# Buffer reuse in the mean-aggregation phase and the running-sum carry in the attention-heads phase of a four-layer GNN kernel

A Trainium2 kernel in raw Bass, reviewed for correctness before it was run.

## The reference

~~~python
import numpy as np
import jax
import jax.numpy as jnp
def _softmax(x, axis=-1):
    return jax.nn.softmax(x, axis=axis)
def _gelu(x):
    return jax.nn.gelu(x, approximate=True)
def _silu(x):
    return jax.nn.silu(x)
def _sigmoid(x):
    return jax.nn.sigmoid(x)
def _layernorm(x, axis=-1, eps=1e-05):
    m = jnp.mean(x, axis=axis, keepdims=True)
    v = jnp.var(x, axis=axis, keepdims=True)
    return (x - m) / jnp.sqrt(v + eps)
def _scatter_add(tgt, idx, src, axis=0):
    return tgt.at[idx].add(src)
def _segment_sum(src, seg, n):
    return jax.ops.segment_sum(src, seg, n)
kernel_name = 'mk_gnn_resnorm_d4_gnn_r32_e98fc3'
def setup_inputs(seed: int=0):
    np.random.seed(seed)
    _w = jnp.asarray
    def _rec_inputs():
        import jax
        import jax.numpy as jnp
        _gk = jax.random.key(seed)
        x = -0.000202 + 1 * jax.random.normal(jax.random.fold_in(_gk, 1), (50000, 128), jnp.float32)
        src = jax.random.randint(jax.random.fold_in(_gk, 2), (25000,), 0, 50000, jnp.int32)
        dst = jax.random.randint(jax.random.fold_in(_gk, 3), (25000,), 0, 50000, jnp.int32)
        _o = jnp.argsort(dst, stable=True)
        src = src[_o]
        dst = dst[_o]
        edge_weight = jax.random.uniform(jax.random.fold_in(_gk, 13), (25000,), jnp.float32, 0.0, 1)
        return (x, src, dst, edge_weight)
    x, src, dst, edge_weight = _rec_inputs()
    def _L0_gnn_setup():
        import jax, jax.numpy as jnp
        import numpy as np
        N_NODES = 50000
        N_EDGES = 25000
        HID = 128
        key = jax.random.key(seed)
        ks = jax.random.split(key, 10)
        s_msg = 1.0 / np.sqrt(2 * HID + 1)
        s_u1 = 1.0 / np.sqrt(2 * HID)
        s_u2 = 1.0 / np.sqrt(HID)
        return {'z': jax.random.normal(ks[0], (N_NODES, HID), dtype=jnp.float32), 'edge_weight': jax.random.uniform(ks[1], (N_EDGES,), dtype=jnp.float32), 'edge_src': jax.random.randint(ks[2], (N_EDGES,), 0, N_NODES), 'edge_dst': jax.random.randint(ks[3], (N_EDGES,), 0, N_NODES), 'Wm': jax.random.normal(ks[4], (2 * HID + 1, HID), dtype=jnp.float32) * s_msg, 'bm': jax.random.normal(ks[5], (HID,), dtype=jnp.float32) * s_msg, 'W1': jax.random.normal(ks[6], (2 * HID, HID), dtype=jnp.float32) * s_u1, 'b1': jax.random.normal(ks[7], (HID,), dtype=jnp.float32) * s_u1, 'W2': jax.random.normal(ks[8], (HID, HID), dtype=jnp.float32) * s_u2, 'b2': jax.random.normal(ks[9], (HID,), dtype=jnp.float32) * s_u2}
    _L0_gnn_all = _L0_gnn_setup()
    _L0_gnn_in = {k: v for k, v in _L0_gnn_all.items() if k in ('Wm', 'bm', 'W1', 'b1', 'W2', 'b2')}
    del _L0_gnn_all
    def _L1_gnn_setup():
        import jax, jax.numpy as jnp
        import numpy as np
        N_NODES = 50000
        N_EDGES = 25000
        DIM = 128
        N_LAYERS = 3
        NEG_SLOPE = 0.2
        key = jax.random.key(seed)
        ks = jax.random.split(key, 6)
        scale = 1.0 / np.sqrt(DIM)
        return {'node_features': jax.random.normal(ks[0], (N_NODES, DIM), dtype=jnp.float32), 'edge_index': jax.random.randint(ks[1], (2, N_EDGES), 0, N_NODES, dtype=jnp.int64), 'W_src': jax.random.normal(ks[2], (N_LAYERS, DIM, DIM), dtype=jnp.float32) * scale, 'W_dst': jax.random.normal(ks[3], (N_LAYERS, DIM, DIM), dtype=jnp.float32) * scale, 'att': jax.random.normal(ks[4], (N_LAYERS, DIM), dtype=jnp.float32) * scale, 'bias': jnp.zeros((N_LAYERS, DIM), dtype=jnp.float32)}
    _L1_gnn_all = _L1_gnn_setup()
    _L1_gnn_in = {k: v for k, v in _L1_gnn_all.items() if k in ('W_src', 'W_dst', 'att', 'bias')}
    del _L1_gnn_all
    def _L2_gnn_setup():
        import jax, jax.numpy as jnp
        import numpy as np
        N_NODES = 3125
        N_EDGES = 50000
        C_IN = 128
        C_OUT = 128
        key = jax.random.key(seed)
        k1, k2, k3, k4, k5 = jax.random.split(key, 5)
        x = jax.random.normal(k1, (N_NODES, C_IN), dtype=jnp.float32)
        edge_src = jax.random.randint(k2, (N_EDGES,), 0, N_NODES, dtype=jnp.int32)
        edge_dst = jax.random.randint(k3, (N_EDGES,), 0, N_NODES, dtype=jnp.int32)
        weight = jax.random.normal(k4, (C_OUT, 2 * C_IN), dtype=jnp.float32) * 0.05
        bias = jax.random.normal(k5, (C_OUT,), dtype=jnp.float32) * 0.05
        return {'x': x, 'edge_src': edge_src, 'edge_dst': edge_dst, 'weight': weight, 'bias': bias}
    _L2_gnn_all = _L2_gnn_setup()
    _L2_gnn_in = {k: v for k, v in _L2_gnn_all.items() if k in ('weight', 'bias')}
    del _L2_gnn_all
    def _L3_gnn_setup():
        import jax, jax.numpy as jnp
        import numpy as np
        NEG_SLOPE = 0.2
        def gat_conv(x, src, dst, n, W, att_src, att_dst, bias, concat):
            H, C = att_src.shape
            xp = (x @ W).reshape(n, H, C)
            a_src = jnp.einsum('nhc,hc->nh', xp, att_src)
            a_dst = jnp.einsum('nhc,hc->nh', xp, att_dst)
            e = jax.nn.leaky_relu(a_src[src] + a_dst[dst], NEG_SLOPE)
            m = jax.ops.segment_max(e, dst, num_segments=n)
            ex = jnp.exp(e - m[dst])
            s = jax.ops.segment_sum(ex, dst, num_segments=n)
            alpha = ex / s[dst]
            out = jax.ops.segment_sum(xp[src] * alpha[:, :, None], dst, num_segments=n)
            out = out.reshape(n, H * C) if concat else out.mean(axis=1)
            return out + bias
        key = jax.random.key(seed)
        ks = jax.random.split(key, 16)
        N, E, D, H = (3125, 50000, 128, 4)
        HID, OUT = (128, 128)
        C = HID // H
        x = jax.random.normal(ks[0], (N, D), dtype=jnp.float32)
        edge_index = jax.random.randint(ks[1], (2, E), 0, N, dtype=jnp.int32)
        g = lambda k, shp: jax.random.normal(k, shp, dtype=jnp.float32) * 0.1
        return {'x': x, 'edge_index': edge_index, 'W1': g(ks[2], (D, H * C)), 'as1': g(ks[3], (H, C)), 'ad1': g(ks[4], (H, C)), 'b1': jnp.zeros((H * C,), jnp.float32), 'W2': g(ks[5], (HID, H * C)), 'as2': g(ks[6], (H, C)), 'ad2': g(ks[7], (H, C)), 'b2': jnp.zeros((H * C,), jnp.float32), 'W3': g(ks[8], (HID, H * OUT)), 'as3': g(ks[9], (H, OUT)), 'ad3': g(ks[10], (H, OUT)), 'b3': jnp.zeros((OUT,), jnp.float32)}
    _L3_gnn_all = _L3_gnn_setup()
    _L3_gnn_in = {k: v for k, v in _L3_gnn_all.items() if k in ('W1', 'as1', 'ad1', 'b1', 'W2', 'as2', 'ad2', 'b2', 'W3', 'as3', 'ad3', 'b3')}
    del _L3_gnn_all
    return {'x': x, 'src': src, 'dst': dst, 'edge_weight': edge_weight, 'L0_gnn_Wm': _L0_gnn_in['Wm'], 'L0_gnn_bm': _L0_gnn_in['bm'], 'L0_gnn_W1': _L0_gnn_in['W1'], 'L0_gnn_b1': _L0_gnn_in['b1'], 'L0_gnn_W2': _L0_gnn_in['W2'], 'L0_gnn_b2': _L0_gnn_in['b2'], 'L1_gnn_W_src': _L1_gnn_in['W_src'], 'L1_gnn_W_dst': _L1_gnn_in['W_dst'], 'L1_gnn_att': _L1_gnn_in['att'], 'L1_gnn_bias': _L1_gnn_in['bias'], 'L2_gnn_weight': _L2_gnn_in['weight'], 'L2_gnn_bias': _L2_gnn_in['bias'], 'L3_gnn_W1': _L3_gnn_in['W1'], 'L3_gnn_as1': _L3_gnn_in['as1'], 'L3_gnn_ad1': _L3_gnn_in['ad1'], 'L3_gnn_b1': _L3_gnn_in['b1'], 'L3_gnn_W2': _L3_gnn_in['W2'], 'L3_gnn_as2': _L3_gnn_in['as2'], 'L3_gnn_ad2': _L3_gnn_in['ad2'], 'L3_gnn_b2': _L3_gnn_in['b2'], 'L3_gnn_W3': _L3_gnn_in['W3'], 'L3_gnn_as3': _L3_gnn_in['as3'], 'L3_gnn_ad3': _L3_gnn_in['ad3'], 'L3_gnn_b3': _L3_gnn_in['b3']}
def reference(x, src, dst, edge_weight, L0_gnn_Wm, L0_gnn_bm, L0_gnn_W1, L0_gnn_b1, L0_gnn_W2, L0_gnn_b2, L1_gnn_W_src, L1_gnn_W_dst, L1_gnn_att, L1_gnn_bias, L2_gnn_weight, L2_gnn_bias, L3_gnn_W1, L3_gnn_as1, L3_gnn_ad1, L3_gnn_b1, L3_gnn_W2, L3_gnn_as2, L3_gnn_ad2, L3_gnn_b2, L3_gnn_W3, L3_gnn_as3, L3_gnn_ad3, L3_gnn_b3):
    import jax
    import jax.numpy as jnp
    def _L0_gnn_ref(z, edge_weight, edge_src, edge_dst, Wm, bm, W1, b1, W2, b2):
        import jax, jax.numpy as jnp
        import numpy as np
        N_NODES = 50000
        N_EDGES = 25000
        HID = 128
        n, H = z.shape
        Wd, Ws, ww = (Wm[:H], Wm[H:2 * H], Wm[2 * H])
        msgs = z[edge_dst] @ Wd + z[edge_src] @ Ws + edge_weight[:, None] * ww[None, :] + bm
        agg = jax.ops.segment_max(msgs, edge_dst, num_segments=n)
        deg = jax.ops.segment_sum(jnp.ones_like(edge_weight), edge_dst, num_segments=n)
        agg = jnp.where(deg[:, None] > 0, agg, jnp.zeros((), dtype=z.dtype))
        W1a, W1b = (W1[:H], W1[H:])
        hidden = jax.nn.relu(z @ W1a + agg @ W1b + b1)
        return hidden @ W2 + b2
    def _L1_gnn_ref(node_features, edge_index, W_src, W_dst, att, bias):
        import jax, jax.numpy as jnp
        import numpy as np
        N_NODES = 50000
        N_EDGES = 25000
        DIM = 128
        N_LAYERS = 3
        NEG_SLOPE = 0.2
        N = node_features.shape[0]
        loops = jnp.arange(N, dtype=edge_index.dtype)
        ei = jnp.concatenate([edge_index, jnp.stack([loops, loops])], axis=1)
        src, dst = (ei[0], ei[1])
        x = node_features
        for l in range(W_src.shape[0]):
            xs = x @ W_src[l]
            xd = x @ W_dst[l]
            h = jax.nn.leaky_relu(xs[src] + xd[dst], negative_slope=NEG_SLOPE)
            e = h @ att[l]
            m = jax.ops.segment_max(e, dst, num_segments=N)
            a = jnp.exp(e - m[dst])
            s = jax.ops.segment_sum(a, dst, num_segments=N)
            alpha = a / (s[dst] + 1e-16)
            out = jax.ops.segment_sum(alpha[:, None] * xs[src], dst, num_segments=N) + bias[l]
            x = jax.nn.relu(out)
        return x
    def _L2_gnn_ref(x, edge_src, edge_dst, weight, bias):
        import jax, jax.numpy as jnp
        import numpy as np
        N_NODES = 3125
        N_EDGES = 50000
        C_IN = 128
        C_OUT = 128
        n = x.shape[0]
        agg = jax.ops.segment_sum(x[edge_src], edge_dst, num_segments=n)
        deg = jax.ops.segment_sum(jnp.ones_like(edge_dst, dtype=x.dtype), edge_dst, num_segments=n)
        inv_w = jnp.where(deg > 0, 1.0 / jnp.maximum(deg, 1.0), 0.0)
        h = agg * inv_w[:, None]
        h = jnp.concatenate([h, x], axis=-1)
        return h @ weight.T + bias
    def _L3_gnn_ref(x, edge_index, W1, as1, ad1, b1, W2, as2, ad2, b2, W3, as3, ad3, b3):
        import jax, jax.numpy as jnp
        import numpy as np
        NEG_SLOPE = 0.2
        def gat_conv(x, src, dst, n, W, att_src, att_dst, bias, concat):
            H, C = att_src.shape
            xp = (x @ W).reshape(n, H, C)
            a_src = jnp.einsum('nhc,hc->nh', xp, att_src)
            a_dst = jnp.einsum('nhc,hc->nh', xp, att_dst)
            e = jax.nn.leaky_relu(a_src[src] + a_dst[dst], NEG_SLOPE)
            m = jax.ops.segment_max(e, dst, num_segments=n)
            ex = jnp.exp(e - m[dst])
            s = jax.ops.segment_sum(ex, dst, num_segments=n)
            alpha = ex / s[dst]
            out = jax.ops.segment_sum(xp[src] * alpha[:, :, None], dst, num_segments=n)
            out = out.reshape(n, H * C) if concat else out.mean(axis=1)
            return out + bias
        n = x.shape[0]
        loops = jnp.arange(n, dtype=edge_index.dtype)
        src = jnp.concatenate([edge_index[0], loops])
        dst = jnp.concatenate([edge_index[1], loops])
        h = jax.nn.relu(gat_conv(x, src, dst, n, W1, as1, ad1, b1, True))
        h = jax.nn.relu(gat_conv(h, src, dst, n, W2, as2, ad2, b2, True))
        return gat_conv(h, src, dst, n, W3, as3, ad3, b3, False)
    edge_index = jnp.stack([src, dst])
    x = _layernorm(x + _L0_gnn_ref(x, edge_weight, src, dst, L0_gnn_Wm, L0_gnn_bm, L0_gnn_W1, L0_gnn_b1, L0_gnn_W2, L0_gnn_b2), axis=-1)
    x = _layernorm(x + _L1_gnn_ref(x, edge_index, L1_gnn_W_src, L1_gnn_W_dst, L1_gnn_att, L1_gnn_bias), axis=-1)
    x = _layernorm(x + _L2_gnn_ref(x, src, dst, L2_gnn_weight, L2_gnn_bias), axis=-1)
    x = _layernorm(x + _L3_gnn_ref(x, edge_index, L3_gnn_W1, L3_gnn_as1, L3_gnn_ad1, L3_gnn_b1, L3_gnn_W2, L3_gnn_as2, L3_gnn_ad2, L3_gnn_b2, L3_gnn_W3, L3_gnn_as3, L3_gnn_ad3, L3_gnn_b3), axis=-1)
    return x
_drawn_inputs = setup_inputs
def setup_inputs(seed=0):
    import zlib
    import numpy as np
    out = dict(_drawn_inputs(seed))
    spreads = {'L1_gnn_bias': (0.0, 0.1),
     'L3_gnn_b1': (0.0, 0.1),
     'L3_gnn_b2': (0.0, 0.1),
     'L3_gnn_b3': (0.0, 0.1)}
    factors = {'edge_weight': 8.0,
     'L0_gnn_bm': 3.269,
     'L1_gnn_W_dst': 8.0,
     'L1_gnn_att': 3.686,
     'L3_gnn_as1': 3.778,
     'L3_gnn_ad1': 8.0,
     'L3_gnn_as2': 8.0,
     'L3_gnn_ad2': 8.0,
     'L3_gnn_as3': 8.0,
     'L3_gnn_ad3': 8.0}
    for name, (base, spread) in spreads.items():
        noise = np.random.default_rng([zlib.crc32(name.encode()), seed]).standard_normal(out[name].shape)
        drawn = base * np.exp(spread * noise) if base else spread * noise
        out[name] = jnp.asarray(drawn.astype(out[name].dtype))
    for name, factor in factors.items():
        out[name] = (out[name] * factor).astype(out[name].dtype)
    return out
~~~

## The kernel before

This version passed the check below.

Parts that the change does not touch are left out, as marked.

~~~python
import concourse.bass as bass
from concourse import mybir
from contextlib import ExitStack
F32 = mybir.dt.float32
I32 = mybir.dt.int32
U8 = mybir.dt.uint8
BF16 = mybir.dt.bfloat16
ALU = mybir.AluOpType
ACT = mybir.ActivationFunctionType
P = 128
N, E = 50000, 25000
CH = 512
TILES = CH // P
DL, EL = 5, 5
NCH = -(-N // (CH * DL)) * DL
ECH = -(-E // (CH * EL)) * EL
NP, EP = NCH * CH, ECH * CH
DIT, EIT = NCH // DL, ECH // EL
NT = EP // P
RP = NT // 2
TAB = NP + EP
HEADS = 4
PARTS = 3
EPS = 1e-5
SLOPE = 0.2
FAR = float(1 << 20)
NEG = -3.0e38
CREDIT = 2 * EL
ENGINES = 5
DEBUG = ()
# ... lines 31 to 42 left out
DENSE_STEPS = [step.split(":") for step in (
    "tensor:t0:8 scalar:f0:9 tensor:m0:12 scalar:f1:9 tensor:r0:15 vector:y0:13 "
    "vector:st0:15 vector:var0:10 scalar:sd0:6 vector:rs0:8 vector:out0:17 sync:z:0 "
    "tensor:t1:8 scalar:f0b:9 tensor:r1:13 sync:stored:0 scalar:xs0:10 tensor:t2:8 scalar:f1b:9 tensor:r2:13 scalar:xs1:10 sync:xs0:0 "
    "tensor:t3:8 scalar:f0c:9 tensor:r3:13 scalar:xs2:10 sync:xs1:0 vector:ya:13 vector:y1:13 sync:xs2:0 "
    "vector:st1:15 vector:var1:10 scalar:sd1:6 vector:rs1:8 vector:out1:17 sync:x4:0 "
# ... lines 49 to 52 left out
DENSE_ROUND = 589
# ... lines 54 to 62 left out
def build(nc, a, out, dbg):
    ctx = ExitStack()
    with ctx:
        def sb(name, shape, dt=F32):
            return ctx.enter_context(nc.sbuf_tensor(name, shape, dt))
        def sem(name):
            return ctx.enter_context(nc.semaphore(name))
        def dram(name, shape, dt=F32):
            kind = "ExternalOutput" if name in dbg else "Internal"
            return nc.dram_tensor(name, shape, dt, kind=kind).ap()
        node_row = dram("node_row", [NP, 1], I32)
        table = [None] + [dram(f"table{i}", [TAB, P]) for i in range(1, 8)]
        own = {0: dram("own0", [EP, P]), 1: dram("own1", [EP, P]), 5: dram("own5", [EP, P])}
        staged = dram("staged", [EP, P])
# ... lines 77 to 81 left out
        G, H, A, B = [lane_buffers(EP + i * EL * CH, EL) for i in range(4)]
# ... lines 83 to 90 left out
        one = sb("one", [1, 1])
        gather_row = sb("gather_row", [P, NT], I32)
        src_col = sb("src_col", [P, NT], I32)
        dst_col = sb("dst_col", [P, NT], I32)
        last_row = sb("last_row", [P, NT], I32)
        idx = [sb(f"idx{l}", [P, TILES], I32) for l in range(EL)]
        idx2 = [sb(f"idx2{l}", [P, TILES], I32) for l in range(EL)]
        shared = sb("shared", [P, EL * CH])
# ... lines 99 to 121 left out
        rs = sb("rs", [P, EL, TILES])
        carry = sb("carry", [P, HEADS])
        eps = sb("eps", [P, 1])
        root = sb("root", [P, 1])
        score_rows = [shared[0:2 * HEADS, l * CH:(l + 1) * CH] for l in range(EL)]
        names_r = "cont contb contz contbz pre suf end".split()
        R = {nm: sb("r_" + nm, [RP, 2 * P]) for nm in names_r}
        frow = sb("frow", [1, 2 * NT])
        erow = sb("erow", [1, 2 * NT + 2])
        ccol = sb("ccol", [RP, 4])
        def tmp(i):
            return work[0:RP, EP + i * 2 * P:EP + (i + 1) * 2 * P]
        T = {nm: tmp(i) for i, nm in enumerate("e s d f b t m w c u di dm".split())}
        bank = [ctx.enter_context(nc.psum_tensor(f"bank{i}", [P, CH], F32)) for i in range(8)]
        def stages(text):
            return {nm: Stage(sem(nm)) for nm in text.split()}
        all_stages = []
        def stage_set(prefix, text):
            got = {nm: Stage(sem(prefix + nm)) for nm in text.split()}
            all_stages.extend(got.values())
            return got
        D = {}
        for engine in ("tensor", "scalar", "vector", "sync"):
            names_ = [name for eng, name, _ in DENSE_STEPS if eng == engine]
            if engine == "sync":
                names_ = ["stored"]
            lane_sems_ = [sem(f"dense_{engine}{l}") for l in range(DL)]
            D.update({nm: Pass(lane_sems_, i, len(names_)) for i, nm in enumerate(names_)})
        LNS = stage_set("sn_", "st var sd rs out")
        E0 = stage_set("e_", "gT a hT s m neg scan h r last")
        GA = stage_set("g_", "idx pre a self b la lb e row stored")
        LA = stage_set("l_", "idx gT a e row stored")
        CA = stage_set("c_", "g h t v relu r rows state last stored")
        CM = stage_set("m_", "idx g t v c last")
        C3 = stage_set("h_", "g h sum t v carry z")
        TL = stage_set("t_", "o y xt x r g state idx")
        s_spread = sem("spread")
        s_phase = sem("phase")
        s_pool = sem("pool_settled")
        s_dve = sem("vector_settled")
        s_w = sem("weights")
        s_const = sem("const")
        s_set, s_setp, s_seta = sem("setup_vector"), sem("setup_tensor"), sem("setup_scalar")
        s_mask, s_map = sem("mask"), sem("map")
        s_vs, s_ts, s_as, s_ds = sem("seg_vector"), sem("seg_tensor"), sem("seg_scalar"), sem("seg_load")
        def lane_sems(name, lanes):
            return [sem(f"{name}{l}") for l in range(lanes)]
        s_z = lane_sems("z_loaded", DL)
        s_zo = lane_sems("dense_store", DL)
        s_in = lane_sems("load", EL)
        s_in2 = lane_sems("load_own", EL)
        s_ew = lane_sems("edge_weights", EL)
        s_ga = lane_sems("gathered", EL)
        s_gb = lane_sems("gathered_dst", EL)
        s_mk = lane_sems("mask_load", 2)
        s_out = lane_sems("scattered", EL)
        s_dsc, s_sc, s_sc2, s_gr = sem("pool_step"), sem("map_scattered"), sem("map_gathered"), sem("gather_rows")
        s_sync = sem("sync_step")
# ... lines 180 to 198 left out
        def settle(eng, s):
            eng.sem_inc(s, 1)
        def transpose4(src, dst, **kw):
            for j in range(TILES):
# ... lines 203 to 225 left out
        MB = EP // 10
# ... lines 227 to 271 left out
        SETUP = "blk0 blk1 mats turned lin fused last node rowmask frow".split()
# ... lines 273 to 279 left out
        def setup_vector(dve):
            v = nc.vector
            link = chain(dve, s_dve)
            dve.sem_inc(s_mask, CREDIT)
            for stage in all_stages:
                dve.sem_inc(stage.sem, CREDIT)
            for l in range(EL):
                dve.sem_inc(s_st[l], 16)
            for nm in ("t0", "f0", "y0", "stored"):
                for l in range(DL):
                    dve.sem_inc(D[nm].sems[l], D[nm].per_round)
            for l in range(DL):
                dve.sem_inc(s_zo[l], 16)
            link(v.memset(same[:, EP:EP + 1], 0))
            link(v.memset(one[:, :], 1.0))
# ... lines 295 to 302 left out
            link(v.tensor_tensor(lastf, dst_col[:, :], nxt_col, ALU.not_equal))
            link(v.scalar_tensor_tensor(tcol, dst_col[:, :], FAR, lastf, ALU.subtract, ALU.mult))
            link(v.tensor_scalar(last_row[:, :], tcol, FAR, None, ALU.add))
            v.tensor_copy(tcol[:, 0:1], tcol[:, 1:2]).then_inc(s_map, 1)
# ... lines 307 to 522 left out
        def dense_scalar(act):
# ... lines 524 to 527 left out
            def step(name, it, l):
                if name in moves:
                    ready, buf, bias = moves[name]
                    D[ready].wait(act, it, l)
                    if name == "xs0":
                        D["stored"].wait(act, it, l)
                    if bias:
                        ins = nc.scalar.activation(d[buf][l], bank[l][:, :], ACT.Relu, bias=c[bias][:, :])
# ... lines 536 to 579 left out
        def dense_vector(dve):
            v = nc.vector
            normed = ["x1", "x4", "x5", "xo"]
            def step(name, it, l):
# ... lines 584 to 611 left out
                else:
                    n = int(name[3:])
                    D[f"rs{n}"].wait(dve, it, l)
                    if n == 1:
                        D["stored"].wait(dve, it, l)
                    for j in range(TILES):
                        ins = v.tensor_scalar(d[normed[n]][l][:, j * P:(j + 1) * P], y[:, j * P:(j + 1) * P],
                                              mv[:, l, j, 0:1], rs[:, l, j:j + 1], ALU.subtract, ALU.mult)
                ins.then_inc(D[name].sems[l], 1)
            dense_rounds(dve, "vector", step)
        def gather4(pool, stage, cols, use, it, i2, par, source, free, into=None):
            for l in range(EL):
                n = num(use, it, l)
# ... lines 625 to 643 left out
        def put_state(dve, src, it, l, signal):
            e0 = at(it, l)
            nc.vector.scalar_tensor_tensor(state[:, bass.ds(e0, CH)], spread_mask(e0), 0.0, src,
                                           ALU.is_equal, ALU.mult).then_inc(signal.sem, 1)
        TAILS = [dict(bias="b2", res=own[0], base=0, keep=(own[1], 0), mat="gS0", to=table[1]),
                 dict(bias=None, res=own[1], base=0, keep=(table[4], NP), mat=None, to=None),
                 dict(bias="l2", res=table[4], base=NP, keep=(own[5], 0), mat="V1", to=table[5]),
                 dict(bias="b3", res=own[5], base=0, keep=None, mat=None, to=None)]
        MAT_USE = {0: 0, 2: 1}
        STEPS = {0: dict(bias="gb0", mat="gS1", to=table[2]), 1: dict(bias="gb1", mat="gS2", to=table[3]),
                 2: dict(bias="gb2"), 3: dict(bias="vb1", mat="V2", to=table[6]), 4: dict(bias="vb2", mat=None, to=table[7])}
        STEP_USE = {0: 0, 1: 1, 3: 2, 4: 3}
        ORDER = [("first", 0), ("weights", 0)]
# ... lines 657 to 671 left out
        def rows_free(sp, phase, k, it, l):
            sp.wait_ge(s_st[l], landed("store", phase, k, it) - 16 * dmas("store", phase, k))
            settle(sp, s_sync)
        def rows_out(eng, phase, it, l):
            eng.wait_ge(s_in2[l], landed("load_own", phase, 0, it))
        def stores_landed(sp, phase, k):
            for l in range(EL):
                sp.wait_ge(s_st[l], landed("store", phase, k, EIT - 1))
        def tail_vector(dve, k, it, into, feat, new):
            for l in range(EL):
                wait_chunk(dve, TL["o"], num(k, it, l))
# ... lines 683 to 685 left out
                if l == EL - 1:
                    last, use = {0: (E0, 0), 1: (CA, 2), 2: (CM, 0)}[k]
                    wait_chunk(dve, last["last"], use * EIT + it)
                nc.vector.tensor_tensor(into[l], bank[l][:, :], H[l], ALU.add).then_inc(TL["y"].sem, 1)
            norm_vector(dve, LNS, EL, it * EL + k * ECH, lambda l: TL["y"].done(num(k, it, l)), TL["y"].sem, into, new)
            for l in range(EL if k in MAT_USE else 0):
                wait_chunk(dve, TL["x"], num(k, it, l))
                put_state(dve, feat[l], it, l, TL["state"])
        def tail_scalar(act, k, it, feat, rows_to):
            norm_scalar(act, LNS, EL, it * EL + k * ECH)
            for l in range(EL if k < 3 else 0):
                wait_chunk(act, TL["xt"], num(k, it, l))
                to = feat[l] if feat else state[:, bass.ds(at(it, l), CH)]
                nc.scalar.activation(to, bank[l][:, :], ACT.Copy).then_inc(TL["x"].sem, 1)
            for l in range(EL if k in MAT_USE else 0):
                wait_chunk(act, TL["r"], num(MAT_USE[k], it, l))
                nc.scalar.activation(rows_to[l], bank[l][:, :], ACT.Copy).then_inc(TL["g"].sem, 1)
        def tail_tensor(pe, k, it, feat, new):
            for l in range(EL):
                wait_chunk(pe, LNS["out"], num(k, it, l))
                transpose4(new[l], bank[l]).then_inc(TL["xt"].sem, 1)
            for l in range(EL if k in MAT_USE else 0):
                wait_chunk(pe, TL["x"], num(k, it, l))
                rows4(feat[l], mats[TAILS[k]["mat"]], bank[l]).then_inc(TL["r"].sem, 1)
        def tail_sync(sp, k, it, new, rows_from):
            tl = TAILS[k]
            for l in range(EL):
# ... lines 713 to 720 left out
        TAIL_PHASE = [("first", 0), ("combine", 2), ("mean", 0), ("heads", 0)]
# ... lines 722 to 771 left out
        def first_scalar(act, use):
            with act.Fori(0, EIT) as it:
                for l in range(EL):
                    wait_chunk(act, E0["gT"], num(0, it, l))
                    wait_chunk(act, TL["state"], num(0, it, l) - EL)
                    nc.scalar.activation(A[l], bank[l][:, :], ACT.Copy).then_inc(E0["a"].sem, 1)
                for l in range(EL):
                    wait_chunk(act, E0["hT"], num(0, it, l))
# ... lines 780 to 785 left out
        def first_vector(dve, use):
            v = nc.vector
            v.memset(carry[:, 0:1], NEG).then_inc(s_cz, 1)
            dve.wait_ge(s_cz, 1)
            with dve.Fori(0, EIT) as it:
# ... lines 791 to 794 left out
                for l in range(EL):
# ... lines 796 to 803 left out
                    v.tensor_tensor_scan(B[l], G[l], bank[l][:, :], B[l - 1][:, CH - 1:CH] if l else carry[:, 0:1],
                                         ALU.add, ALU.max).then_inc(E0["scan"].sem, 1)
                wait_chunk(dve, E0["scan"], num(0, it, EL - 1))
                v.tensor_copy(carry[:, 0:1], B[EL - 1][:, CH - 1:CH]).then_inc(E0["last"].sem, 1)
                tail_vector(dve, 0, it, B, A, B)
        PIECE = EL * CH
        def spread_runs(dve, use):
            for i in reversed(range(EIT)):
# ... lines 812 to 816 left out
                dve.wait_ge(s_spread, dve_step + 1)
                nc.vector.tensor_copy(carry[:, 0:1], piece[:, 0:1]).then_inc(s_spread, 1)
                dve.wait_ge(s_spread, dve_step + 2)
        def spread_done(eng, use):
# ... lines 821 to 864 left out
        def scores2_scalar(act, k):
            with act.Fori(0, EIT // 2) as i2:
                for par in range(2):
                    it = i2 * 2 + par
                    for l in range(EL):
                        wait_chunk(act, GA["pre"], num(k, it, l))
                        nc.scalar.activation(A[l], bank[l][:, :], ACT.Copy).then_inc(GA["a"].sem, 1)
                    for l in range(EL):
                        wait_chunk(act, GA["self"], num(k, it, l))
                        nc.scalar.activation(B[l], bank[l][:, :], ACT.Copy).then_inc(GA["b"].sem, 1)
                    for l in range(EL):
                        wait_chunk(act, GA["stored"], num(k, it, l) - EL)
                        wait_chunk(act, GA["e"], num(k, it, l))
                        nc.scalar.activation(score_rows[l][0:1, :], bank[l][0:1, :], ACT.Copy).then_inc(GA["row"].sem, 1)
        def scores2_vector(dve, k):
            spread_runs(dve, k)
# ... lines 881 to 921 left out
        def scores4_scalar(act, k):
            with act.Fori(0, EIT // 2) as i2:
                for par in range(2):
                    it = i2 * 2 + par
                    for l in range(EL):
                        wait_chunk(act, LA["gT"], num(k, it, l))
                        nc.scalar.activation(A[l], bank[l][:, :], ACT.Copy).then_inc(LA["a"].sem, 1)
                    for l in range(EL):
                        wait_chunk(act, LA["stored"], num(k, it, l) - EL)
                        wait_chunk(act, LA["e"], num(k, it, l))
                        nc.scalar.activation(score_rows[l], bank[l][0:2 * HEADS, :], ACT.Copy)\
# ... lines 933 to 936 left out
        CALLS = [(MEAN, 0, 0)] + [(GAT2, k, 0) for k in range(3)] + [(GAT, k, h) for k in range(3) for h in range(HEADS)]
        TOP = "mf mb mef meb mcar m1 m2 m3 m4 m5 dm".split()
        SUM = "sf sb sef seb scar s1 s2 s3 s4 s5 s6".split()
        VSTEPS = {MEAN: ["w"] + SUM + ["mx", "rec", "alc"],
                  GAT2: TOP + SUM + ["s7", "rec", "al", "as1", "as2", "alc", "asc"],
                  GAT: ["le", "ls", "d"] + TOP + SUM + ["s7", "rec", "al", "as1", "as2", "alc", "asc"]}
        TSTEPS = {MEAN: ["srow", "scol", "tr"]}
# ... lines 944 to 989 left out
        def weights_vector(dve, u):
            v = nc.vector
            for call in calls_of(u):
# ... lines 993 to 1034 left out
                if kind == MEAN:
# ... lines 1036 to 1039 left out
                    continue
                link("s7", v.scalar_tensor_tensor(T["t"], T["t"], 1e-16 if kind == GAT2 else 0.0, T["c"], ALU.add, ALU.add))
                link("rec", v.reciprocal(T["u"], T["t"]))
                link("al", v.tensor_tensor(T["t"], T["w"], T["u"], ALU.mult))
                link("as1", v.tensor_tensor(T["u"], T["c"], T["u"], ALU.mult))
                link("as2", v.tensor_tensor(T["u"], T["u"], R["end"][:, :], ALU.mult))
                dve.wait_ge(s_ts, step(TSTEPS, call, "tr"))
                al_to, as_to = (alpha[:, 0:NT], aself[:, 0:NT]) if kind == GAT2 else (alpha4[:, :, h], aself4[:, :, h])
# ... lines 1048 to 1059 left out
        COMBINES = [(table[1], 1), (table[2], 1), (table[3], 1), (table[5], HEADS), (table[6], HEADS)]
        def combine_sync(sp, k):
# ... lines 1062 to 1071 left out
            def body(it, more):
# ... lines 1073 to 1079 left out
                if k == 2:
                    tail_sync(sp, 1, it, A, None)
                else:
                    for l in range(EL):
# ... lines 1084 to 1086 left out
                for l in range(EL):
                    sp.wait_ge(s_st[l], landed("store", "combine", k, it))
                    sp.sem_inc(CA["stored"].sem, 1)
            load(0, None)
            with sp.Fori(0, EIT - 1) as it:
                body(it, True)
            body(EIT - 1, False)
        def combine_pool(pool, k):
            heads = COMBINES[k][1]
            with pool.Fori(0, EIT) as it:
                for l in range(EL):
                    pool.wait_ge(s_in2[l], landed("load_own", "combine", k, it) - (16 if k == 2 else 0))
                    settle(pool, s_dsc)
                    nc.gpsimd.tensor_tensor(split(H[l], heads), split(H[l], heads), weight_ap(aself, it, l, heads), ALU.mult)\
                      .then_inc(CA["h"].sem, 1)
        def combine_vector(dve, k):
            v = nc.vector
            heads = COMBINES[k][1]
            v.memset(carry[:, 0:1], 0.0).then_inc(s_cz, 1)
            cz[0] += 1
            dve.wait_ge(s_cz, cz[0])
            with dve.Fori(0, EIT) as it:
                for l in range(EL):
                    dve.wait_ge(s_in[l], landed("load", "combine", k, it))
                    v.tensor_tensor(split(G[l], heads), split(G[l], heads), weight_ap(alpha, it, l, heads), ALU.mult)\
                     .then_inc(CA["g"].sem, 1)
                for l in range(EL):
                    if l:
                        wait_chunk(dve, CA["v"], num(k, it, l) - 1)
                    else:
                        wait_chunk(dve, CA["last"], k * EIT + it - 1)
                    wait_chunk(dve, CA["stored"], num(k, it, l) - EL)
                    wait_chunk(dve, CA["t"], num(k, it, l))
                    v.tensor_tensor_scan(A[l], same[:, bass.ds(at(it, l), CH)], bank[l][:, :],
                                         A[l - 1][:, CH - 1:CH] if l else carry[:, 0:1], ALU.mult, ALU.add)\
                     .then_inc(CA["v"].sem, 1)
                wait_chunk(dve, CA["v"], num(k, it, EL - 1))
                v.tensor_copy(carry[:, 0:1], A[EL - 1][:, CH - 1:CH]).then_inc(CA["last"].sem, 1)
                if k == 2:
                    tail_vector(dve, 1, it, A, None, A)
                else:
                    for l in range(EL):
# ... lines 1129 to 1135 left out
        def combine_scalar(act, k):
            if k == 2:
                sqrt_table()
            with act.Fori(0, EIT) as it:
# ... lines 1140 to 1146 left out
                else:
                    for l in range(EL):
                        wait_chunk(act, CA["r"], num(STEP_USE[k], it, l))
                        wait_next_scan(act, k, it, l)
                        nc.scalar.activation(A[l], bank[l][:, :], ACT.Copy).then_inc(CA["rows"].sem, 1)
        def combine_tensor(pe, k):
            with pe.Fori(0, EIT) as it:
# ... lines 1154 to 1160 left out
                    for buf in (G, H):
                        for j in range(TILES):
                            last = nc.tensor.matmul(bank[l][:, j * P:(j + 1) * P], buf[l][:, j * P:(j + 1) * P], ident[:, :],
                                                    start=(buf is G and j == 0), stop=(buf is H and j == TILES - 1),
                                                    is_transpose=True)
                    last.then_inc(CA["t"].sem, 1)
                for l in range(EL):
                    wait_chunk(pe, CA["relu"], num(k, it, l))
                    if k == 2:
                        transpose4(B[l], bank[l]).then_inc(TL["o"].sem, 1)
                    elif STEPS[k]["mat"]:
                        rows4(B[l], mats[STEPS[k]["mat"]], bank[l]).then_inc(CA["r"].sem, 1)
                    else:
                        transpose4(B[l], bank[l]).then_inc(CA["r"].sem, 1)
                if k == 2:
                    tail_tensor(pe, 1, it, None, A)
        S = [shared[:, l * CH:(l + 1) * CH] for l in range(EL)]
        GS = (G, S)
        def mean_sync(sp, k):
            with sp.Fori(0, EIT // 2) as i2:
                for par in range(2):
                    it = i2 * 2 + par
                    for l in range(EL):
                        rows_free(sp, "mean", 0, it, l)
                        sp.dma_start(rows(H[l]), slot_rows(TAILS[2]["res"], at(it, l), TAILS[2]["base"])).then_inc(s_in2[l], 16)
                    tail_sync(sp, 2, it, A, H)
            stores_landed(sp, "mean", 0)
        def mean_pool(pool, k):
            with pool.Fori(0, EIT // 2) as i2:
                for par in range(2):
                    it = i2 * 2 + par
                    gather4(pool, CM["idx"], gather_row, 0, it, i2, par, table[4], [(CM["t"], 2 * EL)], GS)
        def mean_vector(dve, k):
            v = nc.vector
            v.memset(carry[:, 0:1], 0.0).then_inc(s_cz, 1)
            cz[0] += 1
            dve.wait_ge(s_cz, cz[0])
            with dve.Fori(0, EIT // 2) as i2:
                for par in range(2):
                    it = i2 * 2 + par
                    for l in range(EL):
                        gathered(dve, "mean", 0, i2, par, l)
                        v.tensor_tensor(rows(GS[par][l]), rows(GS[par][l]), weight_ap(mean_w, it, l, 1), ALU.mult)\
                         .then_inc(CM["g"].sem, 1)
                    for l in range(EL):
                        if l:
                            wait_chunk(dve, CM["v"], num(0, it, l) - 1)
                        else:
                            wait_chunk(dve, CM["last"], it - 1)
                        rows_out(dve, "mean", it, l)
                        wait_chunk(dve, CM["t"], num(0, it, l))
                        v.tensor_tensor_scan(A[l], same[:, bass.ds(at(it, l), CH)], bank[l][:, :],
                                             A[l - 1][:, CH - 1:CH] if l else carry[:, 0:1], ALU.mult, ALU.add)\
                         .then_inc(CM["v"].sem, 1)
                    wait_chunk(dve, CM["v"], num(0, it, EL - 1))
                    v.tensor_copy(carry[:, 0:1], A[EL - 1][:, CH - 1:CH]).then_inc(CM["last"].sem, 1)
                    tail_vector(dve, 2, it, A, B, A)
        def mean_scalar(act, k):
            with act.Fori(0, EIT // 2) as i2:
                for par in range(2):
                    it = i2 * 2 + par
                    for l in range(EL):
                        wait_chunk(act, TL["r"], num(1, it, l) - EL)
                        wait_chunk(act, TL["state"], num(1, it, l) - EL)
                        nc.scalar.activation(B[l], state[:, bass.ds(at(it, l), CH)], ACT.Copy).then_inc(CM["c"].sem, 1)
                    tail_scalar(act, 2, it, B, H)
        def mean_tensor(pe, k):
            with pe.Fori(0, EIT // 2) as i2:
                for par in range(2):
                    it = i2 * 2 + par
                    for l in range(EL):
                        wait_chunk(pe, CM["g"], num(0, it, l))
                        wait_chunk(pe, TL["g"], num(1, it, l) - EL)
                        transpose4(GS[par][l], bank[l]).then_inc(CM["t"].sem, 1)
                    for l in range(EL):
                        wait_chunk(pe, CM["v"], num(0, it, l))
                        wait_chunk(pe, CM["c"], num(0, it, l))
                        bias_rows("l2", bank[l])
                        rows4_add(A[l], mats["Wa"], bank[l], False)
                        rows4_add(B[l], mats["Wx"], bank[l], True).then_inc(TL["o"].sem, 1)
                    tail_tensor(pe, 2, it, B, A)
        def head_num(it, h, l):
            return it * (HEADS * EL) + (h * EL + l)
        RES, SUM_ROWS, OUT_ROWS, B2, A0, A1 = [lane_buffers(i * EL * CH, EL) for i in range(6)]
        BH, AH = (B, B2), (A0, A1)
        def heads_sync(sp, k):
            with sp.Fori(0, EIT) as it:
                for l in range(EL):
                    for stage in (C3["h"], C3["g"]):
                        wait_chunk(sp, stage, head_num(it, HEADS - 1, l) - HEADS * EL)
                        settle(sp, s_sync)
                    sp.dma_start(rows(G[l]), slot_rows(staged, at(it, l))).then_inc(s_in[l], 16)
                    sp.dma_start(rows(H[l]), slot_rows(table[7], at(it, l), NP)).then_inc(s_in2[l], 16)
                for l in range(EL):
                    wait_chunk(sp, TL["y"], num(3, it, l) - EL)
                    settle(sp, s_sync)
                    sp.dma_start(rows(RES[l]), slot_rows(TAILS[3]["res"], at(it, l))).then_inc(s_ew[l], 16)
        def heads_pool(pool, k):
            first_it = 0
            def products(it, h):
                for l in range(EL):
                    if h == 0:
                        pool.wait_ge(s_in2[l], landed("load_own", "heads", 0, it))
                        settle(pool, s_dsc)
                    wait_chunk(pool, C3["sum"], head_num(it, h, l) - 2 * EL)
                    settle(pool, s_dsc)
                    nc.gpsimd.tensor_tensor(rows(AH[h % 2][l]), rows(H[l]), weight_head(aself, it, l, h), ALU.mult)\
                      .then_inc(C3["h"].sem, 1)
            def scatter(it, l):
                if it is not first_it:
                    pool.wait_ge(s_out[l], it * (16 * TILES))
                    settle(pool, s_dsc)
                nc.gpsimd.tensor_copy(idx[l][:, :], last_row[:, bass.ds(it * (EL * TILES) + l * TILES, TILES)])\
                  .then_inc(TL["idx"].sem, 1)
                pool.wait_ge(TL["idx"].sem, TL["idx"].done(it * EL + l))
                settle(pool, s_dsc)
                wait_chunk(pool, LNS["out"], num(3, it, l))
                settle(pool, s_dsc)
                for j in range(TILES):
                    pool.indirect_dma_start(out, bass.IndirectOffsetOnAxis(ap=idx[l][:, j:j + 1], axis=0),
                                            rows(OUT_ROWS[l])[:, j, :], None, bounds_check=NP - 1,
                                            oob_is_err=False).then_inc(s_out[l], 16)
# ... lines 1283 to 1287 left out
                        scatter(it, l)
            for h in range(HEADS):
                products(0, h)
            step_on(first_it)
            with pool.Fori(0, EIT - 2) as i:
                step_on(i + 1)
            for l in range(EL):
                scatter(EIT - 1, l)
            for l in range(EL):
                pool.wait_ge(s_out[l], EIT * 16 * TILES)
        def heads_vector(dve, k):
            v = nc.vector
            v.memset(carry[:, :], 0.0).then_inc(s_cz, 1)
            cz[0] += 1
            dve.wait_ge(s_cz, cz[0])
            def body(it, others_before):
                for h in range(HEADS):
                    for l in range(EL):
                        n = head_num(it, h, l)
                        wait_chunk(dve, C3["g"], n)
                        wait_chunk(dve, C3["h"], n)
                        v.tensor_tensor(BH[h % 2][l], BH[h % 2][l], AH[h % 2][l], ALU.add).then_inc(C3["sum"].sem, 1)
                    for l in range(EL):
                        n = head_num(it, h, l)
                        wait_chunk(dve, C3["carry"], n - 1)
                        wait_chunk(dve, C3["z"], n - EL)
                        wait_chunk(dve, C3["t"], n)
                        v.tensor_tensor_scan(A[l], same[:, bass.ds(at(it, l), CH)], bank[l % 3][:, :],
                                             carry[:, h:h + 1], ALU.mult, ALU.add).then_inc(C3["v"].sem, 1)
                for l in range(EL):
                    wait_chunk(dve, C3["z"], head_num(it, HEADS - 1, l))
                    dve.wait_ge(s_ew[l], it * 16 + 16 * (EIT + 1))
                    wait_chunk(dve, LNS["out"], num(3, it, l) - EL)
                    v.tensor_tensor(SUM_ROWS[l], bank[3 + l][:, :], RES[l], ALU.add).then_inc(TL["y"].sem, 1)
                for l in range(EL if others_before else 0):
                    dve.wait_ge(s_out[l], it * (16 * TILES))
                    settle(dve, s_settle)
                norm_vector(dve, LNS, EL, it * EL + 3 * ECH, lambda l: TL["y"].done(num(3, it, l)), TL["y"].sem,
                            SUM_ROWS, OUT_ROWS)
            body(0, False)
            with dve.Fori(0, EIT - 1) as i:
                body(i + 1, True)
        def heads_scalar(act, k):
            def weigh(it, h):
                for l in range(EL):
                    if h == 0:
                        act.wait_ge(s_in[l], landed("load", "heads", 0, it))
                    wait_chunk(act, C3["t"], head_num(it, h, l) - 2 * EL)
                    for j in range(TILES):
                        w = alpha[:, bass.ds(it * (EL * TILES * HEADS) + ((l * TILES + j) * HEADS + h), 1)]
                        ins = nc.scalar.activation(BH[h % 2][l][:, j * P:(j + 1) * P], G[l][:, j * P:(j + 1) * P],
                                                   ACT.Copy, scale=w)
                    ins.then_inc(C3["g"].sem, 1)
            def body(it, more):
                for h in range(HEADS):
                    if h + 1 < HEADS:
                        weigh(it, h + 1)
                    elif more:
                        weigh(it + 1, 0)
                    for l in range(EL):
                        wait_chunk(act, C3["v"], head_num(it, h, l))
                        nc.scalar.activation(carry[:, h:h + 1], A[l][:, CH - 1:CH], ACT.Copy)\
                          .then_inc(C3["carry"].sem, 1)
                norm_scalar(act, LNS, EL, it * EL + 3 * ECH)
            sqrt_table()
            weigh(0, 0)
            with act.Fori(0, EIT - 1) as it:
                body(it, True)
            body(EIT - 1, False)
        def heads_tensor(pe, k):
            with pe.Fori(0, EIT) as it:
                for h in range(HEADS):
                    for l in range(EL):
                        n = head_num(it, h, l)
                        wait_chunk(pe, C3["sum"], n)
                        wait_chunk(pe, C3["v"], n - 2)
                        transpose4(BH[h % 2][l], bank[l % 3]).then_inc(C3["t"].sem, 1)
                    for l in range(EL):
                        n = head_num(it, h, l)
                        wait_chunk(pe, C3["carry"], n)
                        if h == 0:
                            wait_chunk(pe, TL["y"], num(3, it, l) - EL)
                            bias_rows("b3", bank[3 + l])
                        rows4_add(A[l], mats[f"q{h}"], bank[3 + l], h == HEADS - 1).then_inc(C3["z"].sem, 1)
        cz = [1]
        @block.sync
        def _(sp):
            setup_sync(sp)
            end_phase(sp)
            dense_sync(sp)
            end_phase(sp, not ORDER)
            run = dict(first=first_sync, scores2=scores2_sync, scores4=scores4_sync,
                       weights=weights_sync, combine=combine_sync, mean=mean_sync, heads=heads_sync)
            for i, (phase, k) in enumerate(ORDER):
                run[phase](sp, k)
                end_phase(sp, i == len(ORDER) - 1)
        @block.gpsimd
        def _(pool):
            setup_pool(pool)
            end_phase(pool)
            map_pool(pool)
            end_phase(pool, not ORDER)
            run = dict(first=first_pool, scores2=scores2_pool, scores4=scores4_pool,
                       weights=weights_pool, combine=combine_pool, mean=mean_pool, heads=heads_pool)
            for i, (phase, k) in enumerate(ORDER):
                run[phase](pool, k)
                end_phase(pool, i == len(ORDER) - 1)
        @block.scalar
        def _(act):
# ... lines 1397 to 1400 left out
            run = dict(first=first_scalar, scores2=scores2_scalar,
                       scores4=scores4_scalar, weights=weights_scalar, combine=combine_scalar, mean=mean_scalar,
                       heads=heads_scalar)
            for i, (phase, k) in enumerate(ORDER):
# ... lines 1405 to 1407 left out
        def _(dve):
# ... lines 1409 to 1412 left out
            run = dict(first=first_vector, scores2=scores2_vector,
                       scores4=scores4_vector, weights=weights_vector, combine=combine_vector, mean=mean_vector,
                       heads=heads_vector)
            for i, (phase, k) in enumerate(ORDER):
# ... lines 1417 to 1419 left out
        def _(pe):
# ... lines 1421 to 1424 left out
            run = dict(first=first_tensor, scores2=scores2_tensor,
                       scores4=scores4_tensor, weights=weights_tensor, combine=combine_tensor, mean=mean_tensor,
                       heads=heads_tensor)
            for i, (phase, k) in enumerate(ORDER):
                run[phase](pe, k)
                end_phase(pe, i == len(ORDER) - 1)
_WEIGHTS = ["L0_gnn_Wm", "L0_gnn_bm", "L0_gnn_W1", "L0_gnn_b1", "L0_gnn_W2", "L0_gnn_b2", "L1_gnn_W_src", "L1_gnn_W_dst",
# ... lines 1432 to 1434 left out
def kernel(**inputs):
# ... lines 1436 to 1454 left out
    args = {k: nc.dram_tensor("in_" + k, v.shape, mybir.dt.from_np(v.dtype), kind="ExternalInput").ap()
            for k, v in arrays.items()}
    out = nc.dram_tensor("out_0", (NP, P), F32, kind="ExternalOutput").ap()
# ... lines 1458 to 1461 left out
~~~

## The change

In the mean phase, the residual sum and its layer norm are written back into the gathered-row buffer of the current parity (`GS[par]`) instead of `A`. The scan can then refill `A` without waiting for the previous trip's stores, and a new `CM["stored"]` stage tells the gather when a parity buffer may be refilled. In the heads phase, each scan takes its start from the last column of the previous lane's output. VectorE saves one carry per head and trip, which removes the ScalarE copy after every lane and the round trip it caused.

~~~diff
--- before.py
+++ after.py
@@ -151,9 +151,9 @@
         E0 = stage_set("e_", "gT a hT s m neg scan h r last")
         GA = stage_set("g_", "idx pre a self b la lb e row stored")
         LA = stage_set("l_", "idx gT a e row stored")
         CA = stage_set("c_", "g h t v relu r rows state last stored")
-        CM = stage_set("m_", "idx g t v c last")
+        CM = stage_set("m_", "idx g t v c last stored")
         C3 = stage_set("h_", "g h sum t v carry z")
         TL = stage_set("t_", "o y xt x r g state idx")
         s_spread = sem("spread")
         s_phase = sem("phase")
@@ -1181,16 +1181,17 @@
                 for par in range(2):
                     it = i2 * 2 + par
                     for l in range(EL):
                         rows_free(sp, "mean", 0, it, l)
+                        sp.sem_inc(CM["stored"].sem, 1)
                         sp.dma_start(rows(H[l]), slot_rows(TAILS[2]["res"], at(it, l), TAILS[2]["base"])).then_inc(s_in2[l], 16)
-                    tail_sync(sp, 2, it, A, H)
+                    tail_sync(sp, 2, it, GS[par], H)
             stores_landed(sp, "mean", 0)
         def mean_pool(pool, k):
             with pool.Fori(0, EIT // 2) as i2:
                 for par in range(2):
                     it = i2 * 2 + par
-                    gather4(pool, CM["idx"], gather_row, 0, it, i2, par, table[4], [(CM["t"], 2 * EL)], GS)
+                    gather4(pool, CM["idx"], gather_row, 0, it, i2, par, table[4], [(CM["stored"], EL)], GS)
         def mean_vector(dve, k):
             v = nc.vector
             v.memset(carry[:, 0:1], 0.0).then_inc(s_cz, 1)
             cz[0] += 1
@@ -1206,16 +1207,15 @@
                         if l:
                             wait_chunk(dve, CM["v"], num(0, it, l) - 1)
                         else:
                             wait_chunk(dve, CM["last"], it - 1)
-                        rows_out(dve, "mean", it, l)
                         wait_chunk(dve, CM["t"], num(0, it, l))
                         v.tensor_tensor_scan(A[l], same[:, bass.ds(at(it, l), CH)], bank[l][:, :],
                                              A[l - 1][:, CH - 1:CH] if l else carry[:, 0:1], ALU.mult, ALU.add)\
                          .then_inc(CM["v"].sem, 1)
                     wait_chunk(dve, CM["v"], num(0, it, EL - 1))
                     v.tensor_copy(carry[:, 0:1], A[EL - 1][:, CH - 1:CH]).then_inc(CM["last"].sem, 1)
-                    tail_vector(dve, 2, it, A, B, A)
+                    tail_vector(dve, 2, it, GS[par], B, GS[par])
         def mean_scalar(act, k):
             with act.Fori(0, EIT // 2) as i2:
                 for par in range(2):
                     it = i2 * 2 + par
@@ -1237,9 +1237,9 @@
                         wait_chunk(pe, CM["c"], num(0, it, l))
                         bias_rows("l2", bank[l])
                         rows4_add(A[l], mats["Wa"], bank[l], False)
                         rows4_add(B[l], mats["Wx"], bank[l], True).then_inc(TL["o"].sem, 1)
-                    tail_tensor(pe, 2, it, B, A)
+                    tail_tensor(pe, 2, it, B, GS[par])
         def head_num(it, h, l):
             return it * (HEADS * EL) + (h * EL + l)
         RES, SUM_ROWS, OUT_ROWS, B2, A0, A1 = [lane_buffers(i * EL * CH, EL) for i in range(6)]
         BH, AH = (B, B2), (A0, A1)
@@ -1308,13 +1308,21 @@
                         wait_chunk(dve, C3["h"], n)
                         v.tensor_tensor(BH[h % 2][l], BH[h % 2][l], AH[h % 2][l], ALU.add).then_inc(C3["sum"].sem, 1)
                     for l in range(EL):
                         n = head_num(it, h, l)
-                        wait_chunk(dve, C3["carry"], n - 1)
+                        if l:
+                            wait_chunk(dve, C3["v"], n - 1)
+                        else:
+                            wait_chunk(dve, C3["carry"], (it - 1) * HEADS + h)
+                        if l == EL - 1:
+                            wait_chunk(dve, C3["carry"], it * HEADS + h - 1)
                         wait_chunk(dve, C3["z"], n - EL)
                         wait_chunk(dve, C3["t"], n)
                         v.tensor_tensor_scan(A[l], same[:, bass.ds(at(it, l), CH)], bank[l % 3][:, :],
-                                             carry[:, h:h + 1], ALU.mult, ALU.add).then_inc(C3["v"].sem, 1)
+                                             A[l - 1][:, CH - 1:CH] if l else carry[:, h:h + 1], ALU.mult, ALU.add)\
+                         .then_inc(C3["v"].sem, 1)
+                    wait_chunk(dve, C3["v"], head_num(it, h, EL - 1))
+                    v.tensor_copy(carry[:, h:h + 1], A[EL - 1][:, CH - 1:CH]).then_inc(C3["carry"].sem, 1)
                 for l in range(EL):
                     wait_chunk(dve, C3["z"], head_num(it, HEADS - 1, l))
                     dve.wait_ge(s_ew[l], it * 16 + 16 * (EIT + 1))
                     wait_chunk(dve, LNS["out"], num(3, it, l) - EL)
@@ -1343,12 +1351,8 @@
                     if h + 1 < HEADS:
                         weigh(it, h + 1)
                     elif more:
                         weigh(it + 1, 0)
-                    for l in range(EL):
-                        wait_chunk(act, C3["v"], head_num(it, h, l))
-                        nc.scalar.activation(carry[:, h:h + 1], A[l][:, CH - 1:CH], ACT.Copy)\
-                          .then_inc(C3["carry"].sem, 1)
                 norm_scalar(act, LNS, EL, it * EL + 3 * ECH)
             sqrt_table()
             weigh(0, 0)
             with act.Fori(0, EIT - 1) as it:
@@ -1363,9 +1367,9 @@
                         wait_chunk(pe, C3["v"], n - 2)
                         transpose4(BH[h % 2][l], bank[l % 3]).then_inc(C3["t"].sem, 1)
                     for l in range(EL):
                         n = head_num(it, h, l)
-                        wait_chunk(pe, C3["carry"], n)
+                        wait_chunk(pe, C3["v"], n)
                         if h == 0:
                             wait_chunk(pe, TL["y"], num(3, it, l) - EL)
                             bias_rows("b3", bank[3 + l])
                         rows4_add(A[l], mats[f"q{h}"], bank[3 + l], h == HEADS - 1).then_inc(C3["z"].sem, 1)
~~~

## The check

The check is the build for the chip, then a run in the instruction-level simulator with its race detector on. The run must end, and the outputs must be finite and agree with the reference within bounds. The ways it can end:

A. it passes
B. a data race: two accesses to the same memory (SBUF, PSUM or DRAM) that nothing orders, a PSUM bank conflict among them
C. a semaphore race: a wait that different increments can meet, or an increment or clear that is not ordered with a wait and can change what the wait sees
D. deadlock or hang: instructions wait on each other for ever, whether the build finds the cycle, the simulator stops, or the run times out
E. NaN or inf turns up in an output or on the way
F. wrong values: finite, but they differ from the reference by more than the check allows
G. a read of memory that was never written or still holds another tile's data, or an access out of bounds
H. the build refuses the kernel: no space, an operand or instruction that the hardware rules do not allow, or a check of the builder such as low-precision accumulation
I. the chip stops the program with an error

## The review, before the run

With the visible constants, EL = 5, EIT = 10, HEADS = 4 and CREDIT = 10. The arithmetic below takes a chunk wait on `n` to mean `CREDIT + n + 1`.

**Refilling `GS[par]`.**
- SP passes `rows_free(sp, "mean", 0, it, l)` once the stores of trip it-1 have landed, then runs `sp.sem_inc(CM["stored"].sem, 1)`.
- The gather of trip it waits with lag EL, so it sees SP's increment of trip it-1. The stores through it-2 have then landed, and it-2 is the last trip that used this parity.
- The PE transpose of `GS[par]` in `tail_tensor` is covered too. The store of `H` must follow `TL["g"]`, which follows `TL["r"]`, `TL["x"]` and `TL["xt"]`.
- In the first trip the target is at most l-5+11 = 10 (l = 4), which the credits meet. `CM` is built by `stage_set`, so the new stage receives credits.
- There is no cycle. Gather it+1 needs only the stores of it-1.

**Writing `GS[par]` inside a trip.** `TL["o"]` follows PE's `CM["t"]` transposes of the same lane, so the sum overwrites rows already consumed. The norm works in place, as it did on `A`. `tail_sync`, `tail_vector` and `tail_tensor` all receive `GS[par]`.

**Rewriting `A` without `rows_out`.** `A` is no longer stored. Its PE readers end at `TL["o"]`, which VectorE awaited in the previous tail. The carry copy is covered by `CM["last"]`.

**Reading `H` (least trust).** `rows_out` also waited on `s_in2[l]`, the load of the residual into `H[l]`. The add `nc.vector.tensor_tensor(into[l], bank[l][:, :], H[l], ALU.add)` still needs that wait, and no other visible chain supplies it.
- Combine 2 enters the same `tail_vector`. `combine_pool` subtracts 16 there, which points to a second `load_own` per trip. A wait for that residual must therefore sit in the hidden lines between `TL["o"]` and the add.
- `TAIL_PHASE` lists a phase for every tail, which suggests that wait is general. If it applied only to k == 1, this would be a race on `H`.

**Heads: carry.**
- `C3["carry"]` now counts one per (it, h). At l = 0 the wait is `(it - 1) * HEADS + h`, the same head one trip earlier. For it = 0 its targets are 7 to 10, which the credits meet.
- The copy waits for scan EL-1 of its head. That also closes its write after read on `carry[:, h:h+1]`.
- At l = EL-1, `it * HEADS + h - 1` keeps the scan from overwriting `A[EL-1]` before the previous head's copy has read it.
- `memset` of all carry columns is awaited through `s_cz`.

**Heads: `A`.** Scan l waits for `C3["v"]` n-1 before it reads `A[l-1]`. The next head cannot rewrite an `A[l]` early. VectorE has waited for the last scan, and `C3["z"]` n-EL covers PE's read.

**Heads: PE and banks.**
- PE waits on `C3["v"]` n before `rows4_add`, which is the true producer.
- Three banks serve five lanes. The nearest earlier user is two chunks back, and `C3["v"]` n-2 covers it.
- Sums stay in banks 3 to 7.
- No visible wait uses the old per-lane carry count.

**Heads: ScalarE running ahead.** `weigh` still waits for `C3["t"]` two heads back before rewriting `BH`, and for `s_in` before reading `G`. SP reloads `G` only after `C3["g"]` of head 3. The norm order is unchanged, and no cycle appears.

**Semaphores and build.** `CM["stored"]` is incremented by SP alone after setup, and `C3["carry"]` by VectorE alone. One semaphore is added, and my rough count stays below the 256 hardware semaphores that the Trainium skill's overview page gives, of which some are reserved.

**Numerics.** The chained start is the same fp32 column that was copied before. All buffers are fp32 `[P, CH]`.

Chances: A 80%, B 10%, C 2%, D 3%, E 1%, F 2%, G 1%, H 1%, I 0%.

Forecast: A

## The result

The version passed the check.

## Which parts matter

Each of these was run through the same check:

- the change without its part at lines 1185 to 1192 (from `sp.dma_start(rows(H[l]), slot_rows(TAILS[2]["res"], at(it, l), TAILS[2`) of the kernel before: failed with a data race ("RaceCondition: Single-core race (core 0) / WRITE(work) without proper synchronization with prior op READ(work) which is PE instruction #11807, but this WRITE is only synchronized with PE instructions through #11745. The current op is SDMA packets on SWDGE queue 0 (qPoolDynamic) engines 0,1,2,3,4,5,6,7,8,9,10,11,12,13,14,15 (#1541 on engine 0). / Prior Instruction I-17989 :  PE Matmult wait:S[sn_out]>=R[PE_tmp_17986] out=[dt.float32@bank0_set:[[512, 128], [1, 128]]] in=[dt.float32@ident_set:[[128, 128], [1, 128]], dt.float32@work_set+25600:[[35840, 128], ")
- the change without its part at lines 1312 to 1316 (from `wait_chunk(dve, C3["carry"], n - 1)`) of the kernel before: deadlocked ("DeadlockException: Deadlock detected! / simulate(): machine quiescent with 13 timeline(s) still parked — deadlock: /   core 0 I-14746: parked on SemWait { wait: SyncWait { sync_type: semaphore, id: 173, ant_name: Some("h_carry"), wait_mode: sem_ge_imm, wait_value: Some(11), wait_reg: None }, receive_overhead_ns: 11 }")
- the change without its part at lines 1347 to 1367 (from `for l in range(EL):`) of the kernel before: failed with a data race ("RaceCondition: Single-core race (core 0) / WRITE(carry) without proper synchronization with prior op WRITE(carry) which is Activation instruction #3774, but this WRITE is only synchronized with Activation instructions through #3753. / Prior Instruction I-9698 : ACT Activation wait:S[h_v]>=R[Activation_tmp_9695] out=[dt.float32@carry_set:[[4, 128], [1, 1]]] in=[dt.float32@work_set+31231:[[35840, 128], [1, 1]], 0, 1, 0] func=ActivationFunctionType.Copy  update:S[h_carry]++1")

## Why

Three places are each tested by a run with one part left out; the first of those parts also holds the `tail_sync` argument. The offsets below rest on EP = 25600 and `lane_buffers(EP + i * EL * CH, EL)`: G starts at 25600, H at 28160, A at 30720 and B at 33280. B ends at 35840, the row length that the messages print for `work`.

**Refilling `GS[par]`.** The norm result now lives in the gather buffer, so that buffer has a later reader than the first transposes. It is read by `tail_tensor` after `wait_chunk(pe, LNS["out"], num(k, it, l))`, and by the stores in `tail_sync`.
- The new wait `[(CM["stored"], EL)]` makes gather `it` wait for SP's increment of trip it-1, which follows `rows_free`. By its formula the stores of trip it-2, the last user of that parity, have then landed.
- Trip 0 needs 6 to 10 and the credits give 10. Trip 1 needs 11 to 15, which SP's five increments of trip 0 supply.
- Without this part the check reports a WRITE(work) by the SWDGE queue against a PE read waiting on `sn_out`. The read starts at `work_set+25600`, which is G[0]. This is the tail's transpose of lane 0. `CM["t"]` counts only the earlier transposes.

**Where the carry wait stands.** In the new code, scan l with l > 0 waits for `C3["v"]` n-1 and reads `A[l - 1][:, CH - 1:CH]`. Only l = 0 reads `carry`, and it waits for `(it - 1) * HEADS + h`. For it = 0 that needs 7 to 10, and 10 credits are there.
- With the old lines back, the run stops on `h_carry` at value 11. Ten credits plus chunk 0 make 11, so this is the wait of scan l = 1 in head 0.
- In code order that wait stands before any VectorE carry copy of head 0, and the ScalarE copies are gone. Whether or not the left-out part takes the new copy with it, nothing can raise the count in time. The waiter is VectorE, the only engine with a printed wait on that stage in this variant.

**One writer for `carry`.** VectorE's copy of column h replaces the ScalarE copies. With ScalarE's copies and PE's old `C3["carry"]` wait kept, the detector reports WRITE(carry) against an earlier ScalarE WRITE(carry).
- The prior write goes to column 0 and reads `work_set+31231`, which is 30720 + 511, the last column of A[0]. It is the old lane-0 copy of head 0.
- Removing those copies also requires PE to wait on `C3["v"]` n, the scan it really needs.

**Small slips, not run.**
- Dropping `wait_chunk(dve, C3["v"], n - 1)` would let a scan read its start too early. The Trainium skill's VectorE perf-modes page says the drain alone does not make a same-engine read after a write safe, and names a semaphore as one remedy.
- The `l == EL - 1` wait orders the last scan explicitly behind the previous head's copy out of `A[EL-1]`. That scan also waits for `C3["v"]` n-1, raised by a scan issued after that copy, so no run shows whether the explicit wait could be left out.

**Not settled.** `rows_out` also waited for the load of `H`. The pass shows that the add in `tail_vector` is ordered behind that load, but the ordering line is not printed. No run isolates the removal of `rows_out`, and the lines of `gather4` and `tail_sync` are largely left out.

## On a chip

No chip run is shown. The simulator's race detector found every access that it met ordered, but what a chip's timing does with this order is open. The new carry chain depends on VectorE waiting for its own scans. The skill's VectorE page supports the need for such waits, and the code contains them.

## The review in hindsight

The forecast was right. The deciding step was to list the later readers of `GS[par]` instead of stopping at the gather's first consumer: "The PE transpose of `GS[par]` in `tail_tensor` is covered too." The run without that part failed on exactly this read, at G[0].

The carry section also held. It counted one increment per (it, h) and found targets 7 to 10 for it = 0. Its convention `CREDIT + n + 1` agrees with the parked value 11 in the deadlocked variant. The remark that `C3["carry"]` is raised "by VectorE alone" concerns the semaphore. The third variant breaks it, since ScalarE raises it too, but the race reported there is between two writes to the `carry` buffer.

The place given least trust, the read of `H`, turned out ordered. The review argued this from the 16 subtracted in `combine_pool` and from `TAIL_PHASE`, and said openly that the wait itself was not visible. No run shown confirms which line supplies it.

## What to carry to other kernels

When a result moves into a buffer that another engine or DMA refills, list every reader of the new contents and check that the refill is ordered behind all of them; a wait on the old last reader alone can become a race, as it did here. When a semaphore goes from one count per lane to one per group, change the producer and every waiter together: here the old waits deadlocked, and the old producer left in place gave a data race on `carry`. Recompute the first trip's targets against the credits.
